# A change to a kernel

A Trainium2 kernel in raw Bass. Each change is traced through the code before it is run; then its result is given, and at the end why.

## The inputs

From the reference program:

~~~python
kernel_name = 'mk_recurrent_d2_jaxref_r8_69b37c'
~~~

The reference program's inputs, by name, type and shape:

~~~text
L0_attn_x: float32 [8, 512, 128]
L0_attn_Wq: float32 [128, 128]
L0_attn_bq: float32 [128]
L0_attn_Wk: float32 [128, 128]
L0_attn_bk: float32 [128]
L0_attn_Wv: float32 [128, 128]
L0_attn_bv: float32 [128]
L0_ffn_gate: float32 [128, 8]
L0_ffn_W1: float32 [8, 128, 256]
L0_ffn_b1: float32 [8, 256]
L0_ffn_W2: float32 [8, 256, 128]
L0_ffn_b2: float32 [8, 128]
L1_attn_norm_w: float32 [128]
L1_attn_in_proj_w: float32 [512, 128]
L1_attn_conv_w: float32 [256, 4]
L1_attn_conv_b: float32 [256]
L1_attn_x_proj_w: float32 [40, 256]
L1_attn_dt_proj_w: float32 [256, 8]
L1_attn_dt_proj_b: float32 [256]
L1_attn_A_log: float32 [256, 16]
L1_attn_D: float32 [256]
L1_attn_out_proj_w: float32 [128, 256]
L1_ffn_centroids: float32 [8, 128]
L1_ffn_gamma: float32 [8, 128]
L1_ffn_beta: float32 [8, 128]
L1_ffn_W1: float32 [8, 512, 128]
L1_ffn_b1: float32 [8, 512]
L1_ffn_W2: float32 [8, 128, 512]
L1_ffn_b2: float32 [8, 128]
~~~

## The kernel

This version passes the check below. Parts that the changes do not touch are left out, as marked.

~~~python
from contextlib import ExitStack
import numpy as np
import concourse.bass as bass
from concourse import mybir
F32 = mybir.dt.float32
BF16 = mybir.dt.bfloat16
I32, U32 = mybir.dt.int32, mybir.dt.uint32
ALU = mybir.AluOpType
# ... lines 9 to 15 stand in the diff
NCH = E * H0 // 128
ST = (T - E) // 128 + E
NG = -(-ST // 4)
HC = H1 // 128
DI, NS, TAPS, RANK = 256, 16, 4, 8
NH = DI // 128
STEPS = NS * NH
# ... lines 23 to 29 stand in the diff
        if c < NCH:
            if c % (NCH // E) == 0:
                out.append(("gb", c // (NCH // E)))
            out.append(("h", c))
        if c >= LAG:
            out.append(("m", c - LAG))
    return out
def tile_steps():
    out = [("xs", 0), ("ld", 1)]
    for j in range(ST + 2):
        if j < ST:
            out.append(("h", j))
        if j % 4 == 1 and j // 4 + 1 < NG:
            k = j // 4 + 1
            out.append(("xs", k))
            if k + 1 < NG:
                out.append(("ld", k + 1))
        if 1 <= j <= ST:
            out.append(("t", j - 1))
# ... lines 49 to 62 stand in the diff
    + at("A", 0.1953, 0.1993, [("b2", 0)]) + at("A", 0.1980, 0.2480, each("p", NT)) + at("A", 0.2783, 0.2883, [("o", 0)])
    + at("A", 0.2180, 0.8074, chunk_steps())
    + at("A", 0.8551, 0.8591, [("silu", 0)]) + at("A", 0.9351, 0.9451, [("ft", 0)])
    + at("H", 0.0400, 0.0500, [("keep", 0)]) + at("H", 0.3100, 0.3200, [("ln1", 0)])
    + at("H", 0.3700, 0.3904, [("x1T", 0), ("hT", 0)]) + at("H", 0.4304, 0.5204, each("xi", NH) + each("z", NH))
    + at("H", 0.5610, 0.5710, [("sc", 0)]) + at("H", 0.6275, 0.6375, [("bc", 0)]) + at("H", 0.6583, 0.6983, each("dl", NH))
    + at("H", 0.7259, 0.7359, [("rk", 0)]) + at("H", 0.7424, 0.7524, [("ln", 0)]) + at("H", 0.7883, 0.8483, each("du", NH))
# ... lines 70 to 82 stand in the diff
def slots(groups):
    return [[(g, s) for t, g, s in PLACES if g in groups and int(t * STEPS) == k] for k in range(STEPS)]
JOBS = {g: [s for gg, s in ORDER if gg == g and (g, s[0]) not in NO_BANK] for g in "AHFC"}
BANK = {}
for _g, _s in ORDER:
    if (_g, _s[0]) not in NO_BANK:
        BANK[_g, _s] = len(BANK) % BANKS
IN_BANK = {g: [[s for s in JOBS[g] if BANK[g, s] == k] for k in range(BANKS)] for g in "AHFC"}
LINKS = {("dve", "A"): 32, ("dve", "H"): 48, ("pool", "A"): 2, ("pool", "H"): 8}
class Batch:
    def __init__(self, eng, reg, plus, products=None):
        self.eng, self.reg, self.plus = eng, reg, plus
# ... lines 95 to 97 left out
    def of(self, k, more=0):
        if self.reg is None:
            return self.plus * k + more
        if k not in self.products:
            self.products[k] = self.eng.snap(self.reg * k)
        return self.products[k] + (self.plus * k + more)
# ... lines 104 to 113 left out
def build(nc, ins, out, xs_dram, ys_dram, kept_dram):
    nc.disable_value_cache = True
    ctx = ExitStack()
    with ctx:
        def sb(name, shape, dt=F32):
            return ctx.enter_context(nc.sbuf_tensor(name, shape, dt))
        def sem(name):
            return ctx.enter_context(nc.semaphore(name))
        hs = sb("hs", [128, 2, H1])
        hsT = sb("hsT", [128, 2, H1])
        W = {"b1r": hs[0:96, 0], "b2r": hs[0:96, 1, 0:D], "before": hs[:, 1, D:D + 128]}
        betaM = hsT[:].rearrange("p a b -> p (a b)")[:, 0:E * 96]
# ... lines 126 to 128 left out
        sel = sb("sel", [96, 32, 128], BF16)
# ... lines 130 to 134 left out
        Aneg = sb("Aneg", [128, NH * NS])
        ident = W["ident"]
# ... lines 137 to 142 left out
        xr = sb("xr", [128, NT, D])
        ot = sb("ot", [128, NT, D])
# ... lines 145 to 161 left out
        cv, ec = prob[:, 0:NH], prob[:, NH:2 * NH]
# ... lines 163 to 175 left out
        gbs = sb("gbs", [128, 2, T])
        hid = sb("hid", [128, 4, T])
        se, g0T = hid[:, 0], hid[:, 1]
# ... lines 179 to 185 left out
        zg = sb("zg", [128, 2, NH, T])
        bc3 = sb("bc3", [96, 2, T], BF16)
        dt8 = sb("dt8", [128, T])
        delta = sb("delta", [128, 2, NH, T])
        du = sb("du", [128, 2, NH, T])
        am = sb("am", [128, NT])
        alpha = sb("alpha", [128, 2, NT])
# ... lines 193 to 199 left out
        posf = sb("posf", [128, NT])
        pos = sb("pos", [128, 2, NT], U32)
        upto = sb("upto", [1, ST, E])
        texf = sb("texf", [1, ST])
# ... lines 204 to 222 stand in the diff
        chain = {k: sem("chain_%s_%s" % k) for k in LINKS}
# ... lines 224 to 232 stand in the diff
        def filled(eng, g, step, b):
            eng.wait_ge(ready[g], b.of(len(JOBS[g]), JOBS[g].index(step) + 1))
        def emptied(eng, g, step, b):
            k = BANK[g, step]
            eng.wait_ge(free[g][k], b.of(len(IN_BANK[g][k]), IN_BANK[g][k].index(step) + 1))
        def bank_free(eng, g, step, it, groups):
# ... lines 239 to 242 left out
            at = run.index((g, step))
            if at:
                gg, s = run[at - 1]
                emptied(eng, gg, s, it + AHEAD[gg])
            else:
                before = jobs_of(groups_of(it.plus - 1) if it.reg is None else "AHF")
# ... lines 249 to 273 stand in the diff
            return ap.rearrange("p (i d) -> p i d", i=NT)
        class Link:
            def __init__(self, eng, who, g, b):
                self.eng, self.key, self.b, self.n = eng, (who, g), b, 0
            def __call__(self, ins):
# ... lines 279 to 281 left out
                self.eng.wait_ge(chain[self.key], self.b.of(LINKS[self.key], self.n))
            def end(self):
                if self.n < LINKS[self.key]:
                    self.eng.sem_inc(chain[self.key], LINKS[self.key] - self.n)
        def run(eng, body, after_first=None, before_scan=None):
# ... lines 287 to 300 left out
        LOADS = {"small": ["ident", "rowsel", "first", "before", "full", "tile_no", "wqT", "wkT", "wvT", "bq", "bk", "bv", "gate"],
# ... lines 302 to 304 left out
                 "ffn1": ["centT", "gammaT", "betaT", "w1f", "b1r", "w2f", "b2r"]}
        @block.sync
        def _(sp):
            def load_x(b):
                n = b.of(1)
                if b.reg is not None:
                    n = nc.s_assert_within(n, 3, NB - 1, skip_runtime_bounds_check_because="the loop ends before the last batch")
# ... lines 312 to 318 stand in the diff
                    if g == "F" and g in groups:
                        b = it
                        tiles_k = min(4, ST - 4 * k)
                        if name == "ld":
                            filled(sp, g, ("xs", k - 1), b)
                            sp.dma_start(xs_in[:, 0:tiles_k], xs_dram[4 * k:4 * k + tiles_k].rearrange("i p d -> p i d")
                                         ).then_inc(sig["xs_ld"], 16)
                        elif name == "st":
# ... lines 327 to 335 stand in the diff
                        sp.sem_inc(sig["sp_go"], 1)
                        load_x(b)
                    elif g == "H" and g in groups and name == "fetch":
                        b = it + 1
                        if "F" in groups:
                            filled(sp, "F", ("xs", NG - 1), it)
                            sp.sem_inc(sig["sp_go"], 1)
                        sp.wait_ge(sig["put"], b.of(16 * NT, 16 * NT))
                        sp.dma_start(xs_in[:], xs_dram[0:4].rearrange("i p d -> p i d")).then_inc(sig["xs_ld"], 16)
                    elif g == "H" and g in groups and name == "keep":
                        b = it + 1
                        since(sp, sig["xr"], b.of(16, -16))
                        sp.sem_inc(sig["sp_go"], 1)
                        sp.wait_ge(sig["x1"], b.of(1, 1))
                        sp.dma_start(kept_dram[1 - par].rearrange("(i p) d -> p i d", p=128), x_tok[:]
                                     ).then_inc(sig["kept"], 16)
                    elif g == "C" and g in groups and name == "xr":
                        b = it + -1
                        since(sp, sig["ot"], b.of(1))
                        sp.sem_inc(sig["sp_go"], 1)
                        sp.wait_ge(sig["kept"], b.of(16, 16))
                        sp.dma_start(xr[:], kept_dram[1 - par].rearrange("(i p) d -> p i d", p=128)
                                     ).then_inc(sig["xr"], 16)
                    elif g == "C" and g in groups and name == "op":
                        b = it + -1
                        sp.wait_ge(sig["ot"], b.of(1, 1))
                        sp.dma_start(out[b.of(1)].rearrange("(i p) d -> p i d", p=128), ot[:]).then_inc(sig["out"], 16)
            load_x(Batch(sp, None, 0))
            for part, names in LOADS.items():
                for name in names:
                    sp.dma_start(W[name][96:96 + RANK] if name == "dtpT" else W[name][:], ins[name][0]).then_inc(loads[part], 16)
            sp.wait_ge(prep_dve, 1)
            for k in range(NG):
                n = min(4, ST - 4 * k)
                sp.dma_start(xs_dram[4 * k:4 * k + n].rearrange("i p d -> p i d"), fe[:, 0:n]).then_inc(sig["xs_zero"], 16)
            run(sp, body)
            sp.wait_ge(sig["out"], 16 * NB)
        @block.tensor
        def _(pe):
            mm = nc.tensor.matmul
            pe.wait_ge(loads["small"], 16 * len(LOADS["small"]))
            pe.wait_ge(prep_dve, 1)
            def a_step(g, step, it, par, groups):
# ... lines 379 to 424 left out
                elif name == "ft":
                    pe.wait_ge(sig["g0T"], b.of(1, 1))
                    for t in range(NT):
                        last = nc.tensor.transpose(w[:, t * 128:(t + 1) * 128], g0T[:, t * 128:(t + 1) * 128], ident[:])
                elif name == "x1T":
                    pe.wait_ge(sig["xn1"], b.of(1, 1))
                    for t in range(NT):
                        last = nc.tensor.transpose(w[:, t * 128:(t + 1) * 128], xn1_tok[:, par, t], ident[:])
                elif name == "hT":
                    pe.wait_ge(sig["ht"], b.of(1, 1))
# ... lines 435 to 472 left out
                if last is not None and (g, name) not in NO_BANK:
                    last.then_inc(ready[g], 1)
            def expert_step(step, b):
                g = "A"
                name, i = step
                if name == "b2":
# ... lines 479 to 482 left out
                    return mm(facc[:], W["b2a"][:], gTf[:], start=True, stop=False)
                if name == "gb":
                    if i == 0:
                        pe.wait_ge(sig["g_split"], b.of(1, 1))
                    return mm(bank(g, step)[:], sel[:, i], g3[:], start=True, stop=True)
# ... lines 488 to 494 stand in the diff
            expert_of = {}
            def f_step(step, it, par, groups):
                b = it
                g = "F"
# ... lines 499 to 505 left out
                if name == "xs":
                    if i == 0:
                        pe.wait_ge(sig["pos"], b.of(1, 1))
                    pe.wait_ge(sig["xs_ld"], b.of(16 * NG, 16 * (i + 1)))
                    for t in range(min(4, ST - 4 * i)):
                        last = nc.tensor.transpose(w[:, t * 128:(t + 1) * 128], xs_in[:, t], ident[:])
                    last.then_inc(ready[g], 1)
                elif name == "h":
                    if i % 4 == 0:
                        emptied(pe, g, ("xs", i // 4), b)
                    mm(w[:], sel[:, bass.ds(e, 1)].rearrange("p a b -> p (a b)"), b1p[:], start=True, stop=False)
                    mm(w[:], xsT[:, i // 4 % 2, i % 4 * 128:(i % 4 + 1) * 128], W["w1f"][:, bass.ds(e * H1, H1)],
                       start=False, stop=True).then_inc(ready[g], 1)
                elif name == "t":
                    emptied(pe, g, ("h", i), b)
                    for c in range(HC):
                        last = nc.tensor.transpose(w[:, c * 128:(c + 1) * 128], hs[:, i % 2, c * 128:(c + 1) * 128], ident[:])
# ... lines 523 to 544 stand in the diff
                pe.wait_ge(sig["yo"], b.of(1, 1))
                for t in range(NT):
                    for h in range(NH):
                        last = mm(bank("C", ("op", 0))[:, t * 128:(t + 1) * 128], du[:, par, h, t * 128:(t + 1) * 128],
                                  W["woutT"][:, h * 128:(h + 1) * 128], start=(h == 0), stop=(h == NH - 1))
                last.then_inc(ready["C"], 1)
            def do(g, step, it, par, groups):
                if g in "AH":
                    a_step(g, step, it, 1 - par, groups)
                elif g == "F":
                    f_step(step, it, par, groups)
                elif step[0] == "op":
                    project(it, groups)
# ... lines 558 to 563 stand in the diff
                    return
                if it.is_(0):
# ... lines 566 to 582 stand in the diff
                pe.wait_ge(prep_dve, 4)
            run(pe, body, beta_products, weights_wait)
        @block.scalar
        def _(act):
            def go(out, in_, func, **k):
                return nc.scalar.activation(out, in_, func, **k)
            def expert_step(step, b):
                g = "A"
                name, i = step
# ... lines 592 to 599 stand in the diff
                    go(hid[:, i % 4], bank(g, step)[:], ACT.Relu, bias=W["b1a"][:, i:i + 1]
                       ).then_inc(free[g][BANK[g, step]], 1)
            def a_step(g, step, b, par):
                name, i = step
                fr = free[g][BANK[g, step]] if (g, name) not in NO_BANK else None
# ... lines 605 to 607 left out
                elif name == "xT":
                    filled(act, g, step, b)
                    since(act, sig["usedA"], b.of(NCH))
                    go(xnT[:], w[:], ACT.Copy).then_inc(fr, 1)
                elif name == "gl":
                    act.wait_ge(sig["g_in"], b.of(1, 1))
                    go(gp[:], gt[:], ACT.Exp).then_inc(sig["g_exp"], 1)
                elif name == "q":
                    filled(act, g, step, b)
                    go(qT, w[:], ACT.Identity, bias=bqs[:], scale=1.0 / D).then_inc(fr, 1)
                elif name == "k":
                    filled(act, g, step, b)
                    go(kT, w[:], ACT.Identity, bias=W["bk"][:]).then_inc(fr, 1)
                elif name == "s":
                    act.wait_ge(sig["smax"], b.of(NT, i + 1))
                    go(prob[:, i], w[:], ACT.Exp, bias=nmax[:, i:i + 1], accum_out=rsum[:, i:i + 1]).then_inc(fr, 1)
                elif name == "p":
                    filled(act, g, step, b)
                    go(probT[:, i], w[:], ACT.Copy).then_inc(fr, 1)
                elif name == "gT":
                    filled(act, g, step, b)
                    go(gTf[:], w[0:E], ACT.Copy)
                    go(g3[:], w[0:96], ACT.Copy).then_inc(sig["g_hi"], 1)
                elif name == "silu":
                    act.wait_ge(sig["usedA"], b.of(NCH, NCH))
                    go(se, facc[:], ACT.Tanh, scale=0.5).then_inc(sig["siluA_e"], 1)
                elif name == "x1T":
                    filled(act, g, step, b)
                    go(xn1T[:], w[:], ACT.Copy).then_inc(fr, 1)
                elif name == "hT":
                    filled(act, g, step, b)
                    go(hT, w[:], ACT.Copy).then_inc(fr, 1)
                elif name == "xi":
                    filled(act, g, step, b)
                    go(xpad[:, i, TAPS - 1:], w[:], ACT.Copy).then_inc(fr, 1)
                elif name == "z":
                    filled(act, g, step, b)
                    go(zr[:, i], w[:], ACT.Copy, scale=0.5)
                    go(ez[:, i], w[:], ACT.Tanh, scale=0.5).then_inc(fr, 1)
                    act.wait_ge(sig["cv"], b.of(NH, i + 1))
                    go(ec[:, i], cv[:, i], ACT.Tanh).then_inc(sig["ec"], 1)
                elif name == "bc":
                    filled(act, g, step, b)
                    go(dt8[96:96 + RANK], w[96:96 + RANK], ACT.Copy)
                    go(bc3[:, par], w[0:96], ACT.Copy).then_inc(sig["bc_hi"], 1)
                elif name == "sc":
                    act.wait_ge(sig["hot"], b.of(1, 1))
                    go(alpha[:, par], am[:], ACT.Exp, scale=-1.0).then_inc(sig["a_exp"], 1)
                elif name == "dl":
                    filled(act, g, step, b)
                    go(rl[:, i], w[:], ACT.Relu, bias=W["dtb"][:, i:i + 1])
                    go(ab[:, i], w[:], ACT.Abs, bias=W["dtb"][:, i:i + 1]).then_inc(fr, 1)
                    emptied(act, g, step, b)
                    go(ab[:, i], ab[:, i], ACT.Exp, scale=-1.0).then_inc(sig["e_out"], 1)
                elif name == "ln":
                    for h in range(NH):
                        act.wait_ge(sig["e_out"], b.of(NH, h + 1))
                        go(cv[:, h], ab[:, h], ACT.Ln, bias=1.0).then_inc(sig["sp"], 1)
            def f_step(step, b, par):
                g = "F"
                name, i = step
                if (g, name) not in NO_BANK:
# ... lines 670 to 712 stand in the diff
                    a_step(g, step, it + AHEAD[g], 1 - par)
                elif g == "F":
                    f_step(step, it, par)
# ... lines 716 to 733 stand in the diff
                            do(g, step, it, par)
            def decay_rates():
                act.wait_ge(loads["mamba"], 16 * len(LOADS["mamba"]))
                go(Aneg[:], W["alog"][:], ACT.Exp).then_inc(prep_act, 1)
# ... lines 738 to 743 left out
        def _(dve):
# ... lines 745 to 773 left out
            def a_step(g, step, b, par, with_a):
                name, i = step
                fr = free[g][BANK[g, step]] if (g, name) not in NO_BANK else None
# ... lines 777 to 786 left out
                elif name == "v":
                    filled(dve, g, step, b)
                    V.tensor_tensor(v_tok, tiles(w[:]), W["bv"][:].unsqueeze(1).broadcast_to([128, NT, D]), ALU.add
                                    ).then_inc(fr, 1)
# ... lines 791 to 793 left out
                elif name == "gl":
# ... lines 795 to 799 left out
                    dve.sem_inc(fr, 1)
# ... lines 801 to 819 left out
                elif name == "o":
                    filled(dve, g, step, b)
                    since(dve, sig["out"], b.of(16, -32))
# ... lines 823 to 830 stand in the diff
                elif name == "ft":
                    filled(dve, g, step, b)
                    V.scalar_tensor_tensor(tmp, tiles(w[:]), 0.5, s_tok, ALU.mult, ALU.mult).then_inc(fr, 1)
                    emptied(dve, g, step, b)
                    since(dve, sig["kept"], b.of(16))
                    V.tensor_tensor(x_tok[:], x_in[:], tmp, ALU.add).then_inc(sig["x1"], 1)
                elif name == "ln1":
                    if with_a:
                        filled(dve, "A", ("o", 0), b + 1)
                    dve.wait_ge(sig["x1"], b.of(1, 1))
                    moments(g, x_tok, "mean1")
                    dve.wait_ge(sig["rstd1"], b.of(1, 1))
# ... lines 843 to 845 left out
                    last.then_inc(sig["xn1"], 1)
                    dve.wait_ge(sig["xn1"], b.of(1, 1))
                    for t in range(NT):
                        last = V.tensor_scalar(ht_tok[:, t], xn1_tok[:, par, t], rstd2[:, t:t + 1], None, ALU.mult)
                    last.then_inc(sig["ht"], 1)
                    lk[g](V.memset(xpad[:, :, 0:TAPS - 1], 0.0))
                elif name == "xi":
# ... lines 853 to 862 left out
                    last.then_inc(sig["cv"], 1)
                elif name == "z":
                    dve.wait_ge(sig["ec"], b.of(NH, i + 1))
# ... lines 866 to 868 left out
                    V.scalar_tensor_tensor(zg[:, par, i], ez[:, i], 1.0, zr[:, i], ALU.add, ALU.mult
                                           ).then_inc(sig["zg"], 1)
                elif name == "bc":
                    split_rest(g, step, b, bc3[:, par], "bc_hi", "bc3")
                elif name == "sc":
# ... lines 874 to 878 left out
                    dve.wait_ge(sig["a_exp"], b.of(1, 1))
                    lk[g](V.tensor_scalar(alpha[:, par], alpha[:, par], 1.0, None, ALU.add))
                    V.reciprocal(alpha[:, par], alpha[:, par]).then_inc(sig["alpha"], 1)
                elif name == "rk":
# ... lines 883 to 898 left out
                    V.tensor_copy(pos[:, par], posf[:]).then_inc(sig["pos"], 1)
                elif name == "dl":
                    dve.wait_ge(sig["e_out"], b.of(NH, i + 1))
                    lk[g](V.tensor_scalar(ez[:, i], ab[:, i], 1.0, -1.0, ALU.add, ALU.add))
                    lk[g](V.scalar_tensor_tensor(ez[:, i], ez[:, i], -1.0, ab[:, i], ALU.mult, ALU.add))
                    V.tensor_tensor(rl[:, i], rl[:, i], ez[:, i], ALU.add).then_inc(sig["e_kept"], 1)
                elif name == "du" and i == 0:
                    finish_delta(dve, V, lk[g], i, b, par)
            def f_step(step, b, par):
                g = "F"
                name, i = step
                if name == "ft":
                    dve.wait_ge(sig["got"], b.of(16 * NT, 16 * NT))
                    dve.wait_ge(sig["alpha"], b.of(1, 1))
                    for t in range(NT):
                        last = V.scalar_tensor_tensor(fe[:, t], fe[:, t], alpha[:, par, t:t + 1],
                                                      xn1_tok[:, par, t], ALU.mult, ALU.add)
                    last.then_inc(sig["r1"], 1)
                    dve.wait_ge(sig["r1"], b.of(1, 1))
# ... lines 918 to 943 stand in the diff
                    V.tensor_tensor(ot[:], tiles(bank("C", step)[:]), xn1_tok[:, par], ALU.add
                                    ).then_inc(free["C"][BANK["C", step]], 1)
                    emptied(dve, "C", step, b)
                    dve.wait_ge(sig["g1"], b.of(1, 1))
                    V.scalar_tensor_tensor(ot[:], ot[:], 0.5, g1[:], ALU.mult, ALU.mult).then_inc(sig["s1"], 1)
            def do(g, step, it, par, groups):
                if g in "AH":
                    a_step(g, step, it + AHEAD[g], 1 - par, "A" in groups)
                elif g == "F":
                    f_step(step, it, par)
                else:
                    c_step(step, it + -1, 1 - par)
            def body(it, par, groups):
# ... lines 957 to 972 stand in the diff
                            do(g, step, it, par, groups)
                for g in "AH":
                    if g in groups:
                        lk[g].end()
            def prepare():
                def own(ins):
                    own.n += 1
                    ins.then_inc(prep_own, 1)
                    dve.wait_ge(prep_own, own.n)
                own.n = 0
                def split(raw, parts, n):
                    own(V.tensor_copy(parts[:], raw))
                    own(V.tensor_tensor(raw, raw, parts[:], ALU.subtract))
                    V.tensor_copy(parts[32:64], raw[32:64])
                    own(V.tensor_copy(midp[64:96, 0:n], raw[64:96]))
                    own(V.tensor_tensor(parts[64:96], raw[64:96], midp[64:96, 0:n], ALU.subtract))
                dve.wait_ge(prep_pe, 1)
# ... lines 990 to 996 stand in the diff
                dve.wait_ge(prep_act, 1)
# ... lines 998 to 1003 stand in the diff
                dve.wait_ge(loads["ffn1"], 16 * len(LOADS["ffn1"]))
                V.memset(betaM, 0.0).then_inc(prep_memset, 1)
                dve.wait_ge(prep_memset, 1)
# ... lines 1007 to 1020 left out
            V.tensor_copy(before_b[:], W["before"])
            V.tensor_scalar(mask_b[:], ident[:], -(2.0 ** 126), None, ALU.mult).then_inc(prep_dve, 1)
            run(dve, body, after_first, prepare)
        @block.gpsimd
        def _(pool):
            G = nc.gpsimd
            lk = {}
            def a_step(g, step, b, par):
                name, i = step
                if name in ("ln0", "ln1"):
# ... lines 1031 to 1033 left out
                    last = G.tensor_tensor(rstd[:], ve[:], neghalf[:], ALU.pow)
                    if name == "ln0":
                        last.then_inc(sig["rstd0"], 1)
                    else:
                        lk[g](last)
                        lk[g](G.tensor_tensor(q2[:], rstd[:], rstd[:], ALU.mult))
# ... lines 1040 to 1047 stand in the diff
                        if b.is_(0):
                            pool.wait_ge(sig["xs_zero"], 16 * NG)
                        since(pool, sig["xs_ld"], b.of(16 * NG))
                        pool.sem_inc(sig["go"], 1)
                    G.indirect_dma_start(xs_dram.rearrange("i p d -> (i p) d"),
                                         bass.IndirectOffsetOnAxis(pos[:, par, i:i + 1], 0),
                                         xn1_tok[:, par, i], None).then_inc(sig["put"], 16)
                elif name == "du" and i == 1:
                    finish_delta(pool, G, lk[g], i, b, par)
            def f_step(step, b, par):
                g = "F"
# ... lines 1059 to 1065 stand in the diff
                                         bass.IndirectOffsetOnAxis(pos[:, par, i:i + 1], 0)).then_inc(sig["got"], 16)
# ... lines 1067 to 1075 stand in the diff
                elif g == "F":
                    f_step(step, it, par)
                elif step[0] == "op":
                    b = it + -1
                    pool.wait_ge(sig["s1"], b.of(1, 1))
                    pool.wait_ge(sig["xr"], b.of(16, 16))
                    G.tensor_tensor(ot[:], ot[:], xr[:], ALU.add).then_inc(sig["ot"], 1)
            def body(it, par, groups):
                for g in "AH":
                    lk[g] = Link(pool, "pool", g, it + AHEAD[g])
# ... lines 1086 to 1096 stand in the diff
                            do(g, step, it, par)
                for g in "AH":
                    if g in groups:
                        lk[g].end()
            run(pool, body)
def layouts(i):
# ... lines 1103 to 1108 left out
    bc3 = np.concatenate([bcrows] * 3 + [xp[:RANK]], 0).T
# ... lines 1110 to 1134 left out
def kernel(**inputs):
# ... lines 1136 to 1145 left out
    xs_dram, ys_dram = (nc.dram_tensor(n, (ST, 128, D), F32, kind="Internal").ap() for n in ("xs_dram", "ys_dram"))
# ... lines 1147 to 1150 left out
~~~

## The check

Each version is built for the chip and then run in the instruction-level simulator with its race detector on. The run must end, and the outputs must be finite and agree with the reference within bounds. A version can fail by a data race, a semaphore race, a deadlock, NaN or inf, wrong values, a read of memory that it has not written, or a refusal by the build. The simulator fills memory that was never written with NaN and refuses most reads of bytes that still belong to an earlier tile. The race detector takes semaphore waits and drains, with what follows from them, as order. Queue order serves between TensorE's matmuls and transposes, except in the row-tile case below; on another engine it does not order a compute instruction's write after an earlier compute instruction's read, whatever the distance. It also counts as data races, when nothing orders them, two engines on one PSUM bank and 32-partition quadrant, reads included; two matmuls from different row tiles of one tiling mode into one bank and quadrant; and two Pool instructions in which different Q7 cores both read or both write the same 16 partitions, the cores being counted from each operand's start partition. A wait on an engine's compute instruction covers its earlier compute instructions. Most reads of SBUF or PSUM bytes last written under another tensor's name are refused, padding included.

## Change 1, to the kernel above

~~~diff
--- before.py
+++ after.py
@@ -9,7 +9,6 @@
 ACT = mybir.ActivationFunctionType
 AX = mybir.AxisListType
 NB, T, D = 8, 512, 128
-SUM_LAG = 2
 NT = T // 128
 E = 8
 H0, H1 = 256, 512
@@ -23,7 +22,10 @@
 EPS = 1e-5
 PAIRED = 1 + (NB - 3) // 2 * 2
 LAG = 3
-BANKS = 4
+BANKS = 3
+ROT = 2
+DECAYS = 4
+STATES = 4
 def chunk_steps():
     out = []
     for c in range(NCH + LAG):
@@ -49,14 +51,16 @@
         if j >= 2:
             out.append(("y", j - 2))
             if (j - 2) % 4 == 3 or j - 2 == ST - 1:
-                out += [("ye", (j - 2) // 4), ("st", (j - 2) // 4)]
+                out.append(("st", (j - 2) // 4))
     return out
+def group_tiles(k):
+    return range(4 * k, min(4 * k + 4, ST))
 def at(group, start, end, steps):
     return [(start + (end - start) * k / len(steps), group, s) for k, s in enumerate(steps)]
 def each(name, n):
     return [(name, i) for i in range(n)]
 PLACES = (
-    at("C", 0.0000, 0.0040, [("xr", 0)]) + at("C", 0.0000, 0.0040, [("y", 0)]) + at("C", 0.0459, 0.0499, [("op", 0)])
+    at("C", 0.0000, 0.0040, [("xr", 0)]) + at("C", 0.0350, 0.0390, [("y", 0)]) + at("C", 0.0700, 0.0740, [("op", 0)])
     + at("A", 0.0000, 0.0100, [("xin", 0)]) + at("A", 0.0300, 0.0400, [("ln0", 0)]) + at("A", 0.0600, 0.0700, [("xT", 0)])
     + at("A", 0.0700, 0.1100, [("gl", 0), ("q", 0), ("k", 0), ("v", 0)])
     + at("A", 0.0889, 0.1016, [("gate", 0)]) + at("A", 0.1147, 0.1894, each("s", NT)) + at("A", 0.1530, 0.1580, [("gT", 0)])
@@ -70,13 +74,14 @@
     + at("H", 0.7583, 0.8183, each("put", NT))
     + at("H", 0.8983, 0.9083, [("fetch", 0)])
     + at("F", 0.0150, 0.8000, tile_steps())
+    + [(max(0.0, (NH * n - 1.5) / STEPS), "F", ("c", n)) for n in range(NS)]
     + at("F", 0.8600, 0.9142, each("get", NT)) + at("F", 0.9676, 0.9716, [("ft", 0)]) + at("F", 0.9850, 0.9890, [("silu", 0)]))
 PLACES.sort(key=lambda x: x[0])
 ORDER = [(g, s) for _, g, s in PLACES]
 assert ORDER.index(("A", ("gT", 0))) < ORDER.index(("A", ("s", NT - 1)))
 NO_BANK = {("A", k) for k in ("xin", "ln0", "gate", "b2", "m", "silu")} | {
     ("H", k) for k in ("keep", "fetch", "ln1", "ln", "du", "put")} | {("C", "xr"), ("C", "y")} | {
-    ("F", k) for k in ("ld", "y", "ye", "st", "get", "ft", "silu")}
+    ("F", k) for k in ("ld", "st", "get", "ft", "silu")}
 AHEAD = {"A": 2, "H": 1, "F": 0, "C": -1}
 def groups_of(it):
     return "".join(g for g in "AHFC" if 0 <= it + AHEAD[g] < NB)
@@ -204,19 +209,17 @@
         texp = sb("texp", [1, 2, ST], I32)
         xs_in = sb("xs_in", [128, 4, D])
         xsT = sb("xsT", [128, 2, T])
-        ys = sb("ys", [128, 4, D])
+        ys = sb("ys", [128, 8, D])
         fe = sb("fe", [128, NT, D])
-        g1 = ys
-        dA = sb("dA", [128, 2, T])
-        st = sb("st", [128, 4, T])
-        Bs = sb("Bs", [128, 2, T])
+        g1 = ys[:, 0:4]
+        diagD = sb("diagD", [128, NH, 128])
+        dA = sb("dA", [128, DECAYS, T])
+        st = sb("st", [128, STATES, T])
         Cs = sb("Cs", [128, 2, T])
-        y = sb("y", [128, NH, T])
         work = [ctx.enter_context(nc.psum_tensor(f"work{k}", [128, T], F32)) for k in range(BANKS)]
         facc = ctx.enter_context(nc.psum_tensor("facc", [128, T], F32))
-        yps = ctx.enter_context(nc.psum_tensor("yps", [128, T], F32))
-        Bps = ctx.enter_context(nc.psum_tensor("Bps", [128, T], F32))
-        Cps = ctx.enter_context(nc.psum_tensor("Cps", [128, T], F32))
+        rot = [ctx.enter_context(nc.psum_tensor(f"rot{k}", [128, T], F32)) for k in range(ROT)]
+        yacc = ctx.enter_context(nc.psum_tensor("yacc", [128, NH, T], F32))
         loads = {k: sem("load_" + k) for k in ("small", "ffn0", "mamba", "ffn1")}
         ready = {g: sem("ready" + g) for g in "AHFC"}
         free = {g: [sem(f"free{g}{k}") for k in range(BANKS)] for g in "AHFC"}
@@ -224,9 +227,12 @@
         prep_act, prep_pe, prep_dve, prep_own, prep_memset = (sem("prep_" + k) for k in ("act", "pe", "dve", "own", "memset"))
         sig = {n: sem(n) for n in (
             "x_in", "stats", "mean0", "rstd0", "xn0", "smax", "g_in", "g_exp", "g_rep", "g_hi", "g_split", "hot",
-            "siluA_e", "g0T", "x1", "mean1", "rstd1", "xn1", "ht", "cv", "pos", "put", "go", "sp_go", "kept", "xr", "xs_ld", "xs_zero", "ye", "ys_out", "got", "ec", "u", "zg", "bc_hi", "bc3",
-            "e_out", "sp", "e_kept", "du0", "du1", "gated_dve", "gated_pool", "usedA", "usedF", "a_exp", "alpha", "r1", "siluF_e",
-            "g1", "B_in", "C_in", "B_out", "C_out", "dA", "dBu0", "dBu1", "scan", "P", "y_sum", "yo", "s1", "ot", "out")}
+            "siluA_e", "g0T", "x1", "mean1", "rstd1", "xn1", "ht", "cv", "pos", "put", "go", "sp_go", "kept", "xr", "xs_ld", "xs_zero", "ys_out0", "ys_out1", "got", "ec", "u", "zg", "bc_hi", "bc3",
+            "e_out", "sp", "e_kept", "du0", "du1", "gated", "usedA", "a_exp", "alpha", "r1", "siluF_e",
+            "g1", "B_in", "dA", "dBu", "scan", "P", "y_sum", "yo", "s1", "ot", "out")}
+        ys_out = (sig["ys_out0"], sig["ys_out1"])
+        def stores_of(half):
+            return len(range(half, NG, 2))
         def since(eng, semaphore, value):
             if not isinstance(value, int) or value > 0:
                 eng.wait_ge(semaphore, value)
@@ -249,25 +255,11 @@
                 if before:
                     gg, s = before[-1]
                     emptied(eng, gg, s, it + (AHEAD[gg] - 1))
-        gated = (sig["gated_dve"], sig["gated_pool"])
-        def gate_hidden(eng, vector, i, b):
-            emptied(eng, "A", ("h", i), b)
-            emptied(eng, "A", ("gb", i // (NCH // E)), b)
-            vector.tensor_tensor(hid[:, i % 4], hid[:, i % 4], gbs[:, i // (NCH // E) % 2], ALU.mult
-                                 ).then_inc(gated[i % 2], 1)
         def finish_delta(eng, vector, link, h, b, par):
             eng.wait_ge(sig["e_kept"], b.of(NH, h + 1))
             eng.wait_ge(sig["sp"], b.of(NH, h + 1))
             link(vector.tensor_tensor(delta[:, par, h], rl[:, h], cv[:, h], ALU.add))
             vector.tensor_tensor(du[:, par, h], delta[:, par, h], u[:, par, h], ALU.mult).then_inc(sig["du%d" % h], 1)
-        dBu = (sig["dBu0"], sig["dBu1"])
-        def scan_input(eng, vector, s, b, par):
-            n, h = divmod(s, NH)
-            if n == 0:
-                eng.wait_ge(sig["du%d" % h], b.of(1, 1))
-            eng.wait_ge(sig["B_out"], b.of(NS, n + 1))
-            since(eng, sig["y_sum"], b.of(STEPS, s - 3))
-            vector.tensor_tensor(st[:, s % 4], Bs[:, n % 2], du[:, par, h], ALU.mult).then_inc(dBu[h], 1)
         def bank(g, step):
             return work[BANK[g, step]]
         def tiles(ap):
@@ -312,7 +304,7 @@
                 sp.dma_start(x_in[:], ins["x"][0][n].rearrange("(i p) d -> p i d", p=128)
                              ).then_inc(sig["x_in"], 16)
             def body(it, par, groups):
-                for k in (NG, 16, 16 * NG, 16 * NT, len(JOBS["F"])):
+                for k in {1, 16, 16 * NG, 16 * NT, len(JOBS["F"])} | {len(x) for x in IN_BANK["F"]}:
                     it.of(k)
                 for g, step in ORDER:
                     name, k = step
@@ -327,9 +319,11 @@
                             if k == 0:
                                 since(sp, sig["got"], b.of(16 * NT))
                                 sp.sem_inc(sig["sp_go"], 1)
-                            sp.wait_ge(sig["ye"], b.of(NG, k + 1))
-                            sp.dma_start(ys_dram[4 * k:4 * k + tiles_k].rearrange("i p d -> p i d"), ys[:, 0:tiles_k]
-                                         ).then_inc(sig["ys_out"], 16)
+                            for i in group_tiles(k):
+                                emptied(sp, g, ("y", i), b)
+                            c = 4 * (k % 2)
+                            sp.dma_start(ys_dram[4 * k:4 * k + tiles_k].rearrange("i p d -> p i d"), ys[:, c:c + tiles_k]
+                                         ).then_inc(ys_out[k % 2], 16)
                     elif g == "A" and g in groups and name == "xin" and not it.is_(-2):
                         b = it + 2
                         sp.wait_ge(sig["x1"], b.of(1))
@@ -488,7 +482,7 @@
                 if name == "h":
                     return mm(bank(g, step)[:], W["w1a"][:, i * 128:(i + 1) * 128], xnT[:], start=True, stop=True)
                 if name == "m":
-                    pe.wait_ge(gated[i % 2], b.of(NCH // 2, i // 2 + 1))
+                    pe.wait_ge(sig["gated"], b.of(NCH, i + 1))
                     return mm(facc[:], W["w2a"][:, i * 128:(i + 1) * 128], hid[:, i % 4],
                               start=False, stop=(i == NCH - 1)).then_inc(sig["usedA"], 1)
             f_par = [0]
@@ -523,22 +517,29 @@
                     last.then_inc(ready[g], 1)
                 elif name == "y":
                     emptied(pe, g, ("t", i), b)
-                    if i % 4 == 0:
-                        since(pe, sig["ye"], b.of(NG, i // 4))
                     e = expert_of[i]
-                    r = yps[:, i % 4 * 128:(i % 4 + 1) * 128]
+                    r = w[:, 0:D]
                     mm(r, sel[:, bass.ds(e, 1)].rearrange("p a b -> p (a b)"), b2p[:], start=True, stop=False)
                     for c in range(HC):
                         last = mm(r, hsT[:, i % 2, c * 128:(c + 1) * 128], W["w2f"][:, bass.ds(e * H1 + c * 128, 128)],
                                   start=False, stop=(c == HC - 1))
-                    last.then_inc(sig["usedF"], 1)
-            def spread(n, b, par):
+                    last.then_inc(ready[g], 1)
+                elif name == "c":
+                    if i == 0:
+                        pe.wait_ge(sig["bc3"], b.of(1, 1))
+                    mm(w[:], sel[:, NS + i], bc3[:, par], start=True, stop=True).then_inc(ready[g], 1)
+            def spread(s, b, par):
+                if s == 0:
+                    pe.wait_ge(sig["bc3"], b.of(1, 1))
+                since(pe, sig["scan"], b.of(STEPS, s - ROT + 1))
+                mm(rot[s % ROT][:], sel[:, s // NH], bc3[:, par], start=True, stop=True).then_inc(sig["B_in"], 1)
+            def add_state(s, b, par):
+                n, h = divmod(s, NH)
                 if n == 0:
-                    pe.wait_ge(sig["bc3"], b.of(1, 1))
-                since(pe, sig["B_out"], b.of(NS, n))
-                mm(Bps[:], sel[:, n], bc3[:, par], start=True, stop=True).then_inc(sig["B_in"], 1)
-                since(pe, sig["C_out"], b.of(NS, n))
-                mm(Cps[:], sel[:, NS + n], bc3[:, par], start=True, stop=True).then_inc(sig["C_in"], 1)
+                    since(pe, sig["yo"], b.of(1))
+                    mm(yacc[:, h], diagD[:, h], u[:, par, h], start=True, stop=False)
+                pe.wait_ge(sig["P"], b.of(STEPS, s + 1))
+                mm(yacc[:, h], ident[:], st[:, s % STATES], start=False, stop=(n == NS - 1)).then_inc(sig["y_sum"], 1)
             def project(it, groups):
                 b, par = it + -1, 1 - f_par[0]
                 bank_free(pe, "C", ("op", 0), it, groups)
@@ -558,6 +559,9 @@
             def body(it, par, groups):
                 f_par[0] = par
                 if "F" not in groups:
+                    if "C" in groups:
+                        for s in range(STEPS - 2, STEPS):
+                            add_state(s, it + -1, 1 - par)
                     for g, step in ORDER:
                         if g in groups:
                             do(g, step, it, par, groups)
@@ -566,17 +570,21 @@
                     spread(0, it, par)
                 deal = slots(groups)
                 for s in range(STEPS):
+                    if s + 1 < STEPS:
+                        spread(s + 1, it, par)
+                    if s >= 2:
+                        add_state(s - 2, it, par)
+                    elif "C" in groups:
+                        add_state(STEPS - 2 + s, it + -1, 1 - par)
                     for g, step in deal[s]:
                         do(g, step, it, par, groups)
-                    if s % NH == 0 and s // NH + 1 < NS:
-                        spread(s // NH + 1, it, par)
-                    elif s == STEPS - NH and "H" in groups:
-                        spread(0, it + 1, 1 - par)
+                if "H" in groups:
+                    spread(0, it + 1, 1 - par)
             def beta_products():
                 pe.wait_ge(loads["ffn1"], 16 * len(LOADS["ffn1"]))
                 pe.wait_ge(prep_dve, 3)
                 for e in range(E):
-                    last = mm(yps[0:96], betaM[:, e * 96:(e + 1) * 96], W["w1f"][:, e * H1:(e + 1) * H1],
+                    last = mm(yacc[0:96, 0], betaM[:, e * 96:(e + 1) * 96], W["w1f"][:, e * H1:(e + 1) * H1],
                               start=(e == 0), stop=(e == E - 1))
                 last.then_inc(prep_pe, 1)
             def weights_wait():
@@ -592,8 +600,7 @@
                 per = NCH // E
                 filled(act, g, step, b)
                 if name == "gb":
-                    for s in gated:
-                        since(act, s, b.of(NCH // 2, (i - 1) * per // 2 if i >= 2 else 0))
+                    since(act, sig["gated"], b.of(NCH, (i - 1) * per if i >= 2 else 0))
                     go(gbs[:, i % 2], bank(g, step)[:], ACT.Copy).then_inc(free[g][BANK[g, step]], 1)
                 else:
                     since(act, sig["usedA"], b.of(NCH, i - 3 if i >= 4 else 0))
@@ -670,43 +677,31 @@
                     filled(act, g, step, b)
                     w, fr = bank(g, step), free[g][BANK[g, step]]
                 if name == "xs":
-                    if i == 0:
-                        since(act, ready[g], b.of(len(JOBS[g])))
-                    elif i >= 2:
-                        filled(act, g, ("h", 4 * i - 5), b)
                     n = min(4, ST - 4 * i) * 128
                     go(xsT[:, i % 2, 0:n], w[:, 0:n], ACT.Copy).then_inc(fr, 1)
                 elif name == "h":
-                    if i >= 2:
-                        filled(act, g, ("t", i - 2), b)
                     go(hs[:, i % 2], w[:], ACT.Relu).then_inc(fr, 1)
                 elif name == "t":
-                    since(act, sig["usedF"], b.of(ST, i - 1 if i >= 2 else 0))
                     go(hsT[:, i % 2], w[:], ACT.Copy).then_inc(fr, 1)
-                elif name == "ye":
-                    act.wait_ge(sig["usedF"], b.of(ST, min(4 * i + 4, ST)))
-                    since(act, sig["ys_out"], b.of(16 * NG, 16 * i))
+                elif name == "y":
+                    if i % 4 == 0:
+                        k = i // 4
+                        since(act, ys_out[k % 2], b.of(16 * stores_of(k % 2), 16 * (k // 2)))
                     if i == 0:
                         since(act, sig["s1"], b.of(1))
-                    n = min(4, ST - 4 * i)
-                    go(ys[:, 0:n], tiles(yps[:])[:, 0:n], ACT.Copy).then_inc(sig["ye"], 1)
+                    go(ys[:, i % 8], w[:, 0:D], ACT.Copy).then_inc(fr, 1)
+                elif name == "c":
+                    since(act, sig["P"], b.of(STEPS, NH * (i - 1)))
+                    go(Cs[:, i % 2], w[:], ACT.Copy).then_inc(fr, 1)
                 elif name == "silu":
                     act.wait_ge(sig["r1"], b.of(1, 1))
                     go(g1[:], fe[:], ACT.Tanh, scale=0.5).then_inc(sig["siluF_e"], 1)
-            def copy_bc(n, b):
-                act.wait_ge(sig["B_in"], b.of(NS, n + 1))
-                for h in range(NH):
-                    since(act, dBu[h], b.of(NS, n - 1))
-                go(Bs[:, n % 2], Bps[:], ACT.Copy).then_inc(sig["B_out"], 1)
-                act.wait_ge(sig["C_in"], b.of(NS, n + 1))
-                since(act, sig["P"], b.of(STEPS, NH * (n - 1)))
-                go(Cs[:, n % 2], Cps[:], ACT.Copy).then_inc(sig["C_out"], 1)
             def decay(s, b, par):
                 n, h = divmod(s, NH)
                 if n == 0:
                     act.wait_ge(sig["du%d" % h], b.of(1, 1))
-                since(act, sig["scan"], b.of(STEPS, s - 1))
-                go(dA[:, s % 2], delta[:, par, h], ACT.Exp, scale=Aneg[:, h * NS + n:h * NS + n + 1]
+                since(act, sig["scan"], b.of(STEPS, s - DECAYS + 1))
+                go(dA[:, s % DECAYS], delta[:, par, h], ACT.Exp, scale=Aneg[:, h * NS + n:h * NS + n + 1]
                    ).then_inc(sig["dA"], 1)
             def do(g, step, it, par):
                 if g in "AH":
@@ -716,18 +711,16 @@
             def body(it, par, groups):
                 if "F" in groups:
                     if it.is_(0):
-                        copy_bc(0, it)
-                    decay(0, it, par)
+                        decay(0, it, par)
+                        decay(1, it, par)
                     deal = slots(groups)
                     for s in range(STEPS):
-                        if s + 1 < STEPS:
-                            decay(s + 1, it, par)
+                        if s + 2 < STEPS:
+                            decay(s + 2, it, par)
+                        elif "H" in groups:
+                            decay(s + 2 - STEPS, it + 1, 1 - par)
                         for g, step in deal[s]:
                             do(g, step, it, par)
-                        if s % NH == 0 and s // NH + 1 < NS:
-                            copy_bc(s // NH + 1, it)
-                        elif s == STEPS - NH and "H" in groups:
-                            copy_bc(0, it + 1)
                 else:
                     for g, step in ORDER:
                         if g in groups:
@@ -823,8 +816,6 @@
                     lk[g](V.reciprocal(rs[:], rsum[:]))
                     V.tensor_tensor(s_tok, tiles(w[:]), rs[:].unsqueeze(2).broadcast_to([128, NT, D]), ALU.mult
                                     ).then_inc(fr, 1)
-                elif name == "h" and i % 2 == 0:
-                    gate_hidden(dve, V, i, b)
                 elif name == "silu":
                     dve.wait_ge(sig["siluA_e"], b.of(1, 1))
                     V.scalar_tensor_tensor(g0T, se, 1.0, facc[:], ALU.add, ALU.mult).then_inc(sig["g0T"], 1)
@@ -918,26 +909,22 @@
                 elif name == "silu":
                     dve.wait_ge(sig["siluF_e"], b.of(1, 1))
                     V.scalar_tensor_tensor(g1[:], g1[:], 1.0, fe[:], ALU.add, ALU.mult).then_inc(sig["g1"], 1)
+            def scan_input(s, b, par):
+                n, h = divmod(s, NH)
+                if n == 0:
+                    dve.wait_ge(sig["du%d" % h], b.of(1, 1))
+                dve.wait_ge(sig["B_in"], b.of(STEPS, s + 1))
+                V.tensor_tensor(rot[s % ROT][:], rot[s % ROT][:], du[:, par, h], ALU.mult).then_inc(sig["dBu"], 1)
             def scan(s, b):
                 dve.wait_ge(sig["dA"], b.of(STEPS, s + 1))
-                dve.wait_ge(dBu[s % NH], b.of(NS, s // NH + 1))
-                V.tensor_tensor_scan(st[:, s % 4], dA[:, s % 2], st[:, s % 4], 0.0, ALU.mult, ALU.add
+                dve.wait_ge(sig["dBu"], b.of(STEPS, s + 1))
+                since(dve, sig["y_sum"], b.of(STEPS, s - STATES + 1))
+                V.tensor_tensor_scan(st[:, s % STATES], dA[:, s % DECAYS], rot[s % ROT][:], 0.0, ALU.mult, ALU.add
                                      ).then_inc(sig["scan"], 1)
-            def add_state(s, b, par):
-                n, h = divmod(s, NH)
-                dve.wait_ge(sig["P"], b.of(STEPS, s + 1))
-                if n == 0:
-                    V.scalar_tensor_tensor(y[:, h], u[:, par, h], W["dskip"][:, h:h + 1], st[:, s % 4],
-                                           ALU.mult, ALU.add).then_inc(sig["y_sum"], 1)
-                else:
-                    dve.wait_ge(sig["y_sum"], b.of(STEPS, s - 1))
-                    V.tensor_tensor(y[:, h], y[:, h], st[:, s % 4], ALU.add).then_inc(sig["y_sum"], 1)
             def c_step(step, b, par):
                 if step[0] == "y":
-                    for s in range(STEPS - SUM_LAG, STEPS):
-                        add_state(s, b, par)
                     dve.wait_ge(sig["y_sum"], b.of(STEPS, STEPS))
-                    V.tensor_tensor(du[:, par], y[:], zg[:, par], ALU.mult).then_inc(sig["yo"], 1)
+                    V.tensor_tensor(du[:, par], yacc[:], zg[:, par], ALU.mult).then_inc(sig["yo"], 1)
                 elif step[0] == "op":
                     filled(dve, "C", step, b)
                     since(dve, sig["out"], b.of(16))
@@ -957,16 +944,12 @@
                 for g in "AH":
                     lk[g] = Link(dve, "dve", g, it + AHEAD[g])
                 if "F" in groups:
-                    scan_input(dve, V, 0, it, par)
                     deal = slots(groups)
                     for s in range(STEPS):
-                        scan(s, it)
-                        if s >= SUM_LAG:
-                            add_state(s - SUM_LAG, it, par)
+                        scan_input(s, it, par)
                         for g, step in deal[s]:
                             do(g, step, it, par, groups)
-                        if s % NH == 1 and s + 1 < STEPS:
-                            scan_input(dve, V, s + 1, it, par)
+                        scan(s, it)
                 else:
                     for g, step in ORDER:
                         if g in groups:
@@ -990,7 +973,7 @@
                 for e in range(E):
                     V.tensor_scalar(W["w1f"][:, e * H1:(e + 1) * H1], W["w1f"][:, e * H1:(e + 1) * H1],
                                     W["gammaT"][:, e:e + 1], None, ALU.mult)
-                own(V.tensor_tensor(W["b1r"], yps[0:96], W["b1r"], ALU.add))
+                own(V.tensor_tensor(W["b1r"], yacc[0:96, 0], W["b1r"], ALU.add))
                 split(W["b1r"], b1p, H1)
                 split(W["b2r"], b2p, D)
                 dve.sem_inc(prep_dve, 1)
@@ -998,6 +981,8 @@
                 V.tensor_scalar(Aneg[:], Aneg[:], -1.0, None, ALU.mult).then_inc(prep_dve, 1)
             def after_first():
                 dve.wait_ge(loads["mamba"], 16 * len(LOADS["mamba"]))
+                for h in range(NH):
+                    V.tensor_scalar(diagD[:, h], ident[:], W["dskip"][:, h:h + 1], None, ALU.mult)
                 V.tensor_scalar(W["conv_w"][:], W["conv_w"][:], 0.5, None, ALU.mult)
                 V.tensor_scalar(W["conv_b"][:], W["conv_b"][:], 0.5, None, ALU.mult)
                 V.tensor_scalar(W["winT"][:], W["winT"][:], W["norm_w"][:], None, ALU.mult).then_inc(prep_dve, 1)
@@ -1040,8 +1025,11 @@
                         lk[g](G.tensor_tensor(q2[:], q2[:], mv[:, :, 1], ALU.mult))
                         lk[g](G.tensor_tensor(q2[:], q2[:], eps[:], ALU.add))
                         G.tensor_tensor(rstd2[:], q2[:], neghalf[:], ALU.pow).then_inc(sig["rstd1"], 1)
-                elif name == "h" and i % 2 == 1:
-                    gate_hidden(pool, G, i, b)
+                elif name == "h":
+                    emptied(pool, "A", ("h", i), b)
+                    emptied(pool, "A", ("gb", i // (NCH // E)), b)
+                    G.tensor_tensor(hid[:, i % 4], hid[:, i % 4], gbs[:, i // (NCH // E) % 2], ALU.mult
+                                    ).then_inc(sig["gated"], 1)
                 elif name == "put":
                     if i == 0:
                         pool.wait_ge(sig["pos"], b.of(1, 1))
@@ -1059,7 +1047,8 @@
                 name, i = step
                 if name == "get":
                     if i == 0:
-                        pool.wait_ge(sig["ys_out"], b.of(16 * NG, 16 * NG))
+                        for k in range(2):
+                            pool.wait_ge(ys_out[k], b.of(16 * stores_of(k), 16 * stores_of(k)))
                         since(pool, sig["g1"], b.of(1))
                         pool.sem_inc(sig["go"], 1)
                     G.indirect_dma_start(fe[:, i], None, ys_dram.rearrange("i p d -> (i p) d"),
@@ -1067,9 +1056,9 @@
             def times_c(s, b):
                 n, h = divmod(s, NH)
                 if h == 0:
-                    pool.wait_ge(sig["C_out"], b.of(NS, n + 1))
+                    emptied(pool, "F", ("c", n), b)
                 pool.wait_ge(sig["scan"], b.of(STEPS, s + 1))
-                G.tensor_tensor(st[:, s % 4], st[:, s % 4], Cs[:, n % 2], ALU.mult).then_inc(sig["P"], 1)
+                G.tensor_tensor(st[:, s % STATES], st[:, s % STATES], Cs[:, n % 2], ALU.mult).then_inc(sig["P"], 1)
             def do(g, step, it, par):
                 if g in "AH":
                     a_step(g, step, it + AHEAD[g], 1 - par)
@@ -1086,11 +1075,11 @@
                 if "F" in groups:
                     deal = slots(groups)
                     for s in range(STEPS):
-                        if s % NH == 0:
-                            scan_input(pool, G, s + 1, it, par)
-                        times_c(s, it)
+                        if s:
+                            times_c(s - 1, it)
                         for g, step in deal[s]:
                             do(g, step, it, par)
+                    times_c(STEPS - 1, it)
                 else:
                     for g, step in ORDER:
                         if g in groups:
~~~

### Trace

1. Hunks in order.
 - Constants: `SUM_LAG` goes; `BANKS` 4→3; `ROT = 2`, `DECAYS = 4`, `STATES = 4`.
 - `tile_steps` drops `ye`; C `y` and `op` move later; 16 F steps `("c", n)` appear; `y` and `c` now take work banks.
 - Buffers: `ys` has 8 tiles, `g1 = ys[:, 0:4]`, `diagD` is new, `dA` doubles, `Bs` and `y` go. PSUM: `yps`, `Bps`, `Cps` become `rot` and `yacc`.
 - Semaphores: `ys_out0/1`, `gated`, `dBu` are single or split anew.
 - SP: snapped products, and `st` waits on `y` copies.
 - PE: `y`, `c`, `spread(s)`, `add_state`, body order, beta products in `yacc`.
 - ACT: `xs`, `h`, `t` lose explicit waits; `y` and `c` copies; decay runs two ahead.
 - DVE: `scan_input` in PSUM, no additions, no gating, `diagD` prepared.
 - Pool: all gating; `times_c` one step late.

2. Space and operands. PSUM is 3 work + facc + 2 rot + `yacc` (2·512·4 = 4096 bytes, two banks) = 8 banks. `yacc` follows six whole banks, so each `yacc[:, h]` is one bank. SBUF gains 2048 (`ys`) + 1024 (`diagD`) + 4096 (`dA`) and loses 4096 + 4096, so it shrinks. The scan takes `rot` as its one PSUM tensor, and `scan_input` and `yo` also have one each. The Trainium skill's PSUM page permits one PSUM tensor input per VectorE instruction. In its gating and in `times_c` Pool touches only `st`, `Cs`, `hid` and `gbs`, all SBUF.

3. Is `rot` overwritten early? `spread(s)` waits `scan >= s-1`, so scans 0..s-2 have finished. Bank `s % 2` last served s-2. At s=2 it waits for 1, at s=31 for 30. For the next batch's s=0 the value is 32k-1, so scan 30 is done, which used `rot[0]`. `scan_input` waits `B_in >= s+1`, and `scan` waits `dBu >= s+1` before reading its own engine's result. Closed.

4. Is a state overwritten before PE has added it? `scan(s)` waits `y_sum >= s-3`, meaning `add_state(s-4)` is complete. For s=0 the value 32k-3 covers state 28, in slot 0. Pool writes `st` after `scan >= s+1`; PE reads after `P >= s+1`. Closed.

5. Does this chain cycle? PE slot s issues `spread(s+1)`, needing scan s-1, then `add_state(s-2)`, needing P of s-2, then the slot's jobs. DVE slot s needs `spread(s)`, from PE slot s-1, and ends with `scan(s)`, needing `add_state(s-4)`, from PE slot s-2. Pool slot s needs scan s-1. ACT issues `decay(s+2)` in slot s and waits for s-1 scans. Every edge goes to an earlier slot or earlier in the same one.
 At the boundary, PE slots 0 and 1 add states 30 and 31 of the previous batch; Pool issued `times_c(31)` at the end of the earlier body. C `y` is at 0.035·32 = 1.12, slot 1, and its `y_sum` wait is met by PE slot 1. `op` at 2.24 is slot 2. PE's `add_state(0)` in slot 2 waits for `yo`, from DVE slot 1. In the final body without F, PE adds both states before `op`. No cycle.

6. Accumulation in `yacc`. For n=0 `mm(yacc[:, h], diagD[:, h], u[:, par, h], start=True, stop=False)` starts each bank; the identity products continue to n=15. The two open groups lie in different banks, so neither clears the other's bits. Is `u` ready, since this product precedes the P wait? In slot 2 `spread(3)` has already waited for scans 0 and 1, hence both `du` products, which read `u`. `diagD` is written before the `prep_dve` increment on `winT`, and PE waits `prep_dve` 4 before the scan. The `b1r` read of `yacc[0:96, 0]` precedes DVE's later `prep_dve` increment. Old `yacc` is protected by the `yo` wait. Is `u` rewritten under PE? The next write of that parity is in a later body, after DVE's `y_sum` waits. Closed.

7. `dA` has four slots: `decay(s)` waits `scan >= s-3`, covering s-4. Slots 30 and 31 issue decays 0 and 1 of the next batch with waits 32k-3 and 32k-2, covering scans 28 and 29. `du` for that batch comes at slots 25 and 26, so the `du` wait is met. The first batch issues both in `it.is_(0)`.

8. `c` copies. `(2n-1.5)` puts `c` n in slot 2n-2, and c0 in slot 0. ACT waits P `2(n-1)`, so products through 2n-3 are done, the last users of `Cs[n % 2]`. Pool makes 2n-3 first in its slot 2n-2, needing only a scan at the end of slot 2n-3. `times_c(2n)` then waits `emptied` for c n. c0 waits 32k-2, freeing n=14's buffer; c1 waits for all 32. No circular wait through a bank held by `c`.

9. The removed ACT waits. `xs`, `h` and `t` keep `filled`. `ready["F"]` counts PE completions in ORDER, and the Trainium skill's TensorE page says that matmuls complete in program order. `h(i)` follows `t(i-2)`; `t(i)`, traced at j=i+1, follows `y(i-2)` from j=i; `xs(2)` at j=5 follows h0..h3, the readers of `xsT[0]`. Each overwritten buffer's readers are therefore covered.

10. `ys`. ST = 504//128 + 8 = 11, NG = 3. Stores 0 and 2 use half 0, store 1 half 1. y(8) waits `ys_out0` at 32b+16; store 2 follows y(8..10), so stores 0 and 2 never share a wait ambiguously. y(4) waits 16b on `ys_out1`. SP waits each tile's `emptied`. Pool waits both halves in full before `get`, and `got` leads to `r1` and ACT's write of `g1`. y(0) waits `s1`, after the last `g1` reader.

11. Gating. Pool waits for `h` and `gb`; PE `m` waits `gated >= i+1`. ACT `gb(i)` waits 2(i-1), i.e. chunks through 2i-3, both users of `gbs[i % 2]`; these come earlier in ORDER. `h(i)` waits for m(i-4), also earlier. Pool writes alone increment `gated`.

12. Same-engine hazards on DVE. `yo` writes `du` after DVE's scan inputs read it; its `y_sum` wait reaches back through P and `scan` to those reads. `zg` is rewritten by `z` after DVE's `op` waited `filled("C")`, which PE issues after `yo`. Pool's new write of `du` is behind `s1`, thus behind `project`'s reads. Closed.

13. Three work banks. Apart from a count that is never reached, a deadlock over a work bank needs a step whose emptying depends on work issued later. The printed consumers of `z`, `dl`, `s`, `gb`, `h`, `c` and `y` wait on earlier work only; `z` releases its bank before its `cv` wait. The DVE part of `s` and the body of `bank_free` are partly left out, so they are not judged.

14. Weighing. No fault follows from the printed lines. The riskiest access is `scan` overwriting `st` that PE still reads; `since(dve, sig["y_sum"], b.of(STEPS, s - STATES + 1))` closes it. The remaining risk is a bank dependency in omitted lines. The forecast is a pass.

Verdict before the run: it passes the check (chance of passing: 83 in 100).

### Result

The version passed the check.

## Why change 1 passed

A near version failed with a semaphore race:

~~~text
SemaphoreRace: Activation (I-10281) waits for semaphore $157 ys_out >= 16, which can be met by SP (I-114) (incremented it to 16) and also by SP (I-119) (incremented it to 32): on hardware the wait may pass after either.
~~~

From that version to this one:

~~~diff
--- before.py
+++ after.py
@@ -228,7 +228,10 @@
         sig = {n: sem(n) for n in (
             "x_in", "stats", "mean0", "rstd0", "xn0", "smax", "g_in", "g_exp", "g_rep", "g_hi", "g_split", "hot",
-            "siluA_e", "g0T", "x1", "mean1", "rstd1", "xn1", "ht", "cv", "pos", "put", "go", "sp_go", "kept", "xr", "xs_ld", "xs_zero", "ys_out", "got", "ec", "u", "zg", "bc_hi", "bc3",
+            "siluA_e", "g0T", "x1", "mean1", "rstd1", "xn1", "ht", "cv", "pos", "put", "go", "sp_go", "kept", "xr", "xs_ld", "xs_zero", "ys_out0", "ys_out1", "got", "ec", "u", "zg", "bc_hi", "bc3",
             "e_out", "sp", "e_kept", "du0", "du1", "gated", "usedA", "a_exp", "alpha", "r1", "siluF_e",
             "g1", "B_in", "dA", "dBu", "scan", "P", "y_sum", "yo", "s1", "ot", "out")}
+        ys_out = (sig["ys_out0"], sig["ys_out1"])
+        def stores_of(half):
+            return len(range(half, NG, 2))
         def since(eng, semaphore, value):
             if not isinstance(value, int) or value > 0:
@@ -321,5 +324,5 @@
                             c = 4 * (k % 2)
                             sp.dma_start(ys_dram[4 * k:4 * k + tiles_k].rearrange("i p d -> p i d"), ys[:, c:c + tiles_k]
-                                         ).then_inc(sig["ys_out"], 16)
+                                         ).then_inc(ys_out[k % 2], 16)
                     elif g == "A" and g in groups and name == "xin" and not it.is_(-2):
                         b = it + 2
@@ -683,5 +686,6 @@
                 elif name == "y":
                     if i % 4 == 0:
-                        since(act, sig["ys_out"], b.of(16 * NG, 16 * (i // 4 - 1) if i >= 8 else 0))
+                        k = i // 4
+                        since(act, ys_out[k % 2], b.of(16 * stores_of(k % 2), 16 * (k // 2)))
                     if i == 0:
                         since(act, sig["s1"], b.of(1))
@@ -1044,5 +1048,6 @@
                 if name == "get":
                     if i == 0:
-                        pool.wait_ge(sig["ys_out"], b.of(16 * NG, 16 * NG))
+                        for k in range(2):
+                            pool.wait_ge(ys_out[k], b.of(16 * stores_of(k), 16 * stores_of(k)))
                         since(pool, sig["g1"], b.of(1))
                         pool.sem_inc(sig["go"], 1)
~~~

The near version breaks in the reuse of `ys`. It now holds eight tiles, so store 1 can start while store 0 is still reading tiles 0–3.

In the near version all three stores of a batch raised one `ys_out`. Before copy y(8) overwrites tile 0, ACT waited for `16 * (i // 4 - 1)` = 16, meant as store 0. The message says the wait can be met by SP I-114 or I-119; only the stores raise it, and SP issues them in order, so these are stores 0 and 1 of the first batch. Store 2 cannot be one of the pair, because SP issues it only after y(8) has been emptied.

The passing version raises `ys_out[k % 2]`, and y(8) waits for 32b+16 on half 0. Only stores 0 and 2 use that semaphore. Store 2 waits for copies 8–10, which come after this wait, so only store 0 can meet it. Half 1 has one store per batch.

The rule, that a wait must not be met by different increments, comes from the message. The Trainium skill's DMA page gives the chip's reason: two DMAs in flight on one semaphore can fill the count together before the first has landed. The near version on a chip is not run.

The kernel before the change also had one `ys_out`, but its `ye` k waited for 16k, so all earlier stores were done first.

The trace in hindsight. Step 10 decided it: with ST = 11 and NG = 3 it put stores 0 and 2 on one semaphore and store 1 on the other, and noted that store 2 follows y(8..10). The near version's message shows that one semaphore with a wait for 16 does not pass the check when store 1's increment is ordered neither after that wait nor after store 0's. Step 13 left the DVE part of `s` and part of `bank_free` unjudged because those lines are left out; the pass settles that doubt for deadlock in the simulator. The pass also bears out, for the checker, the orders argued for `rot`, `st`, `dA` and `Cs` in steps 3, 4, 7 and 8.

To carry over. When a buffer is enlarged so that two DMA stores can be in flight, check that each wait for one store uses a semaphore that no other store raises, unless the waiter already knows that other store done, or its increment is ordered after the wait or after the increments that the wait counts.
